# A change to a kernel

A Trainium2 kernel in raw Bass. Each change is traced through the code before it is run; then its result is given, and at the end why.

## The inputs

From the reference program:

~~~python
kernel_name = 'mk_decoder_preln_d2_seqx_r4_2c236e'
~~~

The reference program's inputs, by name, type and shape:

~~~text
x: float32 [2, 1024, 256]
ctx_768: float32 [2, 64, 192]
mask_BxS2_bk0: bool [2, 64]
L0_attn_ln1_g: float32 [256]
L0_attn_ln1_b: float32 [256]
L0_attn_wq: float32 [256, 256]
L0_attn_wk: float32 [256, 256]
L0_attn_wv: float32 [256, 256]
L0_attn_wo: float32 [256, 256]
L0_attn_bo: float32 [256]
L0_attn_ln2_g: float32 [256]
L0_attn_ln2_b: float32 [256]
L0_attn_w_ff1: float32 [256, 1024]
L0_attn_b_ff1: float32 [1024]
L0_attn_w_ff2: float32 [1024, 256]
L0_attn_b_ff2: float32 [256]
L0_attn_w_d: float32 [256, 256]
L0_attn_b_d: float32 [256]
L0_xattn_ln_x_g: float32 [192]
L0_xattn_ln_x_b: float32 [192]
L0_xattn_ln_l_g: float32 [256]
L0_xattn_ln_l_b: float32 [256]
L0_xattn_qn_g: float32 [64]
L0_xattn_kn_g: float32 [64]
L0_xattn_Wq: float32 [256, 256]
L0_xattn_Wkv: float32 [512, 192]
L0_xattn_Wlkv: float32 [512, 256]
L0_xattn_Wo: float32 [256, 256]
L0_xattn_bo: float32 [256]
L0_ffn_wf: float32 [256, 256]
L0_ffn_uf: float32 [256, 256]
L0_ffn_bf: float32 [256]
L0_ffn_wi: float32 [256, 256]
L0_ffn_ui: float32 [256, 256]
L0_ffn_bi: float32 [256]
L0_ffn_wc: float32 [256, 256]
L0_ffn_uc: float32 [256, 256]
L0_ffn_bc: float32 [256]
L0_ffn_wo: float32 [256, 256]
L0_ffn_uo: float32 [256, 256]
L0_ffn_bo: float32 [256]
L0_ffn_in_c: float32 [256]
L1_attn_Wqkv: float32 [16, 256, 48]
L1_attn_bqkv: float32 [16, 48]
L1_attn_Wout: float32 [256, 256]
L1_attn_bout: float32 [256]
L1_xattn_wq: float32 [256, 256]
L1_xattn_bq: float32 [256]
L1_xattn_wk: float32 [192, 256]
L1_xattn_bk: float32 [256]
L1_xattn_wv: float32 [192, 256]
L1_xattn_bv: float32 [256]
L1_xattn_wo: float32 [256, 256]
L1_xattn_bo: float32 [256]
L1_ffn_router_w: float32 [256, 8]
L1_ffn_w0_kernel: float32 [8, 256, 1368]
L1_ffn_w1_kernel: float32 [8, 256, 1368]
L1_ffn_wo_kernel: float32 [8, 1368, 256]
~~~

## The kernel

This version passes the check below. Parts that the changes do not touch are left out, as marked.

~~~python
from contextlib import ExitStack
import concourse.bass as bass
from concourse import mybir
F32 = mybir.dt.float32
BF16 = mybir.dt.bfloat16
F32R = mybir.dt.float32r
U8 = mybir.dt.uint8
ALU = mybir.AluOpType
ACT = mybir.ActivationFunctionType
AX = mybir.AxisListType.X
P = 128
B, S, D = 2, 1024, 256
# ... lines 13 to 440 left out
def cross_attention_layer(nc, c):
    H, DH = 4, 64
# ... lines 443 to 448 left out
    with ExitStack() as ctx:
# ... lines 450 to 571 left out
        with nc.Fori(0, B) as b:
# ... lines 573 to 589 left out
            with nc.Block() as block:
                def rest_of(engine, t, high, rest, first, done):
                    for n in range(4):
# ... lines 593 to 595 left out
                        engine.tensor_tensor(rest[at], t[at], high[at].bitcast(F32), ALU.subtract).then_inc(done.sem)
# ... lines 597 to 601 left out
                def _(pe):
                    for name, base, first, done in (("x_wq", 0, 0, s["q_proj"]), ("x_wlkv", 4, 0, s["k_proj"])):
                        for m in range(FT):
                            for j in range(NCH):
# ... lines 606 to 608 left out
                                mm.then_inc(done.sem)
# ... lines 610 to 701 left out
                def _(act):
                    for n in range(8):
                        m, j = (n % 4) // 2, n % 2
                        done = s["q_proj"] if n < 4 else s["k_proj"]
                        act.wait_ge(*done(n % 4 + 1))
# ... lines 707 to 709 left out
                    for f, ready, done in ((ACT.Ln, s["ms_max"], s["ms_log"]), (ACT.Exp, s["ms_log"], s["inv"])):
                        for n in range(8):
# ... lines 712 to 714 left out
                            act.activation(half, half, f, scale=1.0 if f == ACT.Ln else -0.5).then_inc(done.sem)
# ... lines 716 to 855 left out
                                    pe.matmul(c.bank(n % 8), c.w(w, k, m * P, P), xn_all[:, k, bass.ds(b * S + j * CH, CH)],
                                              start=(k == 0), stop=False)
                                for k in range(FT):
                                    mm = pe.matmul(c.bank(n % 8), c.w(u, k, m * P, P), cell[:, k, j * CH:(j + 1) * CH],
                                                   start=False, stop=(k == 1))
                                mm.then_inc(s["gate_in"].sem)
                                n += 1
                @block.scalar
                def _(act):
                    n = 0
                    for j in range(NCH):
                        for m in range(FT):
                            for i, (_, _, bias) in enumerate(GATES):
                                act.wait_ge(*s["gate_in"](n + 1))
                                act.activation(gates[i][:, m, j * CH:(j + 1) * CH], c.bank(n % 8),
                                               ACT.Tanh if i == 2 else ACT.Sigmoid, bias=c.v(bias, m)).then_inc(s["gate"].sem)
                                n += 1
                @block.vector
                def _(dve):
                    f, i, g = gates
                    for j in range(NCH):
                        dve.wait_ge(*s["gate"](NG * FT * (j + 1)))
                        for m in range(FT):
                            at = lambda t: t[:, m, j * CH:(j + 1) * CH]
                            n = FT * j + m + 1
                            dve.tensor_tensor(at(fed), at(i), at(g), ALU.mult).then_inc(s["fed"].sem)
                            dve.tensor_tensor(at(cell), at(f), at(cell), ALU.mult).then_inc(s["kept"].sem)
                            dve.wait_ge(*s["fed"](n))
                            dve.wait_ge(*s["kept"](n))
                            dve.tensor_tensor(at(cell), at(cell), at(fed), ALU.add).then_inc(s["cell"].sem)
        with nc.Fori(0, B) as b:
            set_round(b, s2)
            with nc.Block() as block:
                @block.tensor
                def _(pe):
                    for m in range(FT):
                        for j in range(NCH):
                            for k in range(FT):
                                pe.matmul(c.bank(2 * m + j), c.w("f_wo", k, m * P, P), xn_all[:, k, bass.ds(b * S + j * CH, CH)],
                                          start=(k == 0), stop=False)
                            for k in range(FT):
                                mm = pe.matmul(c.bank(2 * m + j), c.w("f_uo", k, m * P, P), cell[:, k, j * CH:(j + 1) * CH],
                                               start=False, stop=(k == 1))
                            mm.then_inc(s2["o_done"].sem)
                @block.scalar
                def _(act):
                    for n in range(FT * NCH):
                        act.wait_ge(*s2["o_done"](n + 1))
                        m, j = divmod(n, NCH)
                        act.activation(fed[:, m, j * CH:(j + 1) * CH], c.bank(n), ACT.Tanh, bias=c.v("f_bo", m)).then_inc(s2["tanh"].sem)
                @block.vector
                def _(dve):
                    for n in range(FT * NCH):
                        dve.wait_ge(*s2["tanh"](n + 1))
                        m, j = divmod(n, NCH)
                        xs = c.xT[:, m, bass.ds(b * S + j * CH, CH)]
                        dve.tensor_tensor(xs, xs, fed[:, m, j * CH:(j + 1) * CH], ALU.add).then_inc(s2["x_done"].sem)
        clear_signals(nc, ln, s, s2, also=[first])
Q_PART = (0, 0, 0, 1, 1, 2)
K_PART = (0, 1, 2, 0, 1, 0)
QUAD = 4
def score_pieces():
    out = []
    for qi in range(TT):
        for half, first in enumerate(range(0, (qi + 1) * P, CH)):
            n = min(CH, (qi + 1) * P - first)
            per = min(QUAD, CH // n)
            out += [(qi, first, n, list(range(h, h + per)), half) for h in range(0, QUAD, per)]
    return out
def causal_attention_layer(nc, c):
    H, DH = 16, 16
    SCALE = DH ** -0.5
    QUADS = H // QUAD
    STEPS = B * QUADS
    HALVES = 2 * STEPS
    ROWS, SHIFT = len(Q_PART) * DH, 2
    LOADS = 2 * len(Q_PART) * 16
    PAD = 32
    RING = 16
    SCORES, TILES = 3, 4
# ... lines 936 to 942 stand in the diff
    width = lambda ki, half: (half + 1) * CH - max(ki * P, half * CH)
    pairs_upto = lambda hs: 6 * (hs // 2) + (2 if hs % 2 == 0 else 6)
    first_group = lambda hs: 2 * pairs_upto(hs - 1) if hs else 0
    def pieces_upto(hs):
# ... lines 947 to 963 stand in the diff
    assert upto[-1] == NPC * STEPS
    order = []
    for slot in range(-1, QUAD * len(groups)):
        for p in range(upto[slot] if slot >= 0 else 0, upto[slot + 1]):
            order.append(("piece", p))
            if turned_after(p) is not None:
                order.append(("shift", turned_after(p)))
        if slot >= 0:
            (hs, ki), x = groups[slot // QUAD], slot % QUAD
            if hs >= 1 and ki == 3 and x == 1:
                order.append(("out", hs - 1))
            if hs == 2 * QUADS + 1 and ki in (0, 2):
                order.append(("turn" if ki == 0 else "project", 0, x))
    order += [("out", HALVES - 1)] + [("turn", B - 1, x) for x in range(4)] + [("project", B - 1, x) for x in range(4)]
    nth = {what: n for n, what in enumerate(order)}
    with ExitStack() as ctx:
        norm_s = signals(nc, ctx, "bn", norm_signals())
        pr = signals(nc, ctx, "bp", dict(q_proj=4, k_proj=4, v_proj=4, q_raw=4, k_raw=4, v_copied=4))
        s = signals(nc, ctx, "b", dict(part=0, rest=0, last_part=0, stored=0, later_part=0, later_stored=0, ones=0, masks=0, k_ones=0,
                                       loaded0=0, loaded1=0, loaded2=0, shifted0=0, shifted1=0, made=0, read=0,
                                       max_step=0, parts=0, scored=0, expd=0, av=0, out_copied=0, inv=0))
        set_round(0, s)
        loaded = [s["loaded0"], s["loaded1"], s["loaded2"]]
        shifted = [s["shifted0"], s["shifted1"]]
        sb = lambda name, shape, dt=F32: ctx.enter_context(nc.sbuf_tensor(name, shape, dt))
        ident16 = sb("b_ident16", [P, P], BF16)
        future = sb("b_future", [P, P], BF16)
        past = sb("b_past", [P, P], BF16)
        q_parts = sb("b_q_parts", [P, 3, FT, S], BF16)
        k_parts = sb("b_k_parts", [P, 3, FT, S], BF16)
        q_stack = sb("b_q_stack", [P, 2, QUAD, S], BF16)
        k_stack = sb("b_k_stack", [P, 2, QUAD, S], BF16)
        mx = sb("b_mx", [P, 2, TT, QUAD])
        shift = sb("b_shift", [P, 2, 4, SHIFT * QUAD], BF16)
        stage = sb("b_stage", [SHIFT * QUAD, 2, CH], BF16)
        inv = sb("b_inv", [P, 2, 4, QUAD])
        q_dram = nc.dram_tensor("b_q_dram", (B, 3, D, S), BF16, kind="Internal").ap()
        k_dram = nc.dram_tensor("b_k_dram", (B, 3, D, S), BF16, kind="Internal").ap()
        xn_all = c.spent_weights()
        first = FT * T
        v_aug = c.weights[:, first:first + B * TT * H * PAD].rearrange("p (t h n) -> p t h n", t=B * TT, h=H)
        after = first + B * TT * H * PAD
        assert after + FT * S == c.mats["b_wq"][0] + FT * D
        spare = c.weights[:, 0:first].bitcast(BF16).rearrange("p (a h n) -> p a h n", a=2, h=QUAD)
        qs = [q_stack[:, 0], q_stack[:, 1], spare[:, 0]]
        ks = [k_stack[:, 0], k_stack[:, 1], spare[:, 1]]
        probs = [c.arena[:, i * CH:(i + 1) * CH] for i in range(RING)]
        o, ot = c.slot(4), c.slot(5)
        o_t = o.rearrange("p a n -> p (a n)").rearrange("p (t n) -> p t n", t=TT)
        heads_out = c.ln[:].rearrange("p a n -> p (a n)")[:, 0:CH]
        raw_of = ((c.slot(0), c.slot(1)),
                  (c.weights[:, after:after + FT * S].rearrange("p (m t) -> p m t", m=FT), c.slot(5)))
        norm_both(nc, c, norm_s, xn_all)
        score = lambda slot: c.bank(slot % SCORES)
        out_tile = c.bank(SCORES)
        ring_bank = lambda what: c.bank(SCORES + 1 + nth[what] % TILES)
        with nc.Block() as block:
            @block.sync
            def _(sync):
                def loads(n):
                    b, quad = divmod(n, QUADS)
                    a = n % 3
                    if n == 2:
                        pr["v_proj"].round = 1
                        sync.wait_ge(*pr["v_proj"](4))
                    if n >= 3:
                        sync.wait_ge(*s["scored"](QUAD * first_group(2 * (n - 2))))
                    by_head = lambda ap: ap.rearrange("(h d) n -> d h n", d=DH)
                    rows = slice(quad * QUAD * DH, (quad + 1) * QUAD * DH)
                    for r in range(len(Q_PART)):
                        sync.dma_start(qs[a][r * DH:(r + 1) * DH], by_head(q_dram[b, Q_PART[r], rows, :]))\
                            .then_inc(loaded[a].sem, 16)
                        sync.dma_start(ks[a][r * DH:(r + 1) * DH], by_head(k_dram[b, K_PART[r], rows, :]))\
                            .then_inc(loaded[a].sem, 16)
                def store(b, n, i, done):
                    dram, parts = ((q_dram, q_parts), (k_dram, k_parts))[n]
                    sync.dma_start(dram[b, i].rearrange("(m p) n -> p m n", p=P), parts[:, i, :, :]).then_inc(done.sem, 16)
                def keep_shift(hs):
                    _, _, half = part_of(hs)
                    sync.wait_ge(*s["read"](nth["shift", hs] + 1))
                    for i in range(SHIFT):
                        sync.dma_start(qs[hs // 2 % 3][ROWS + i:ROWS + i + 1, :, half * CH:(half + 1) * CH],
                                       stage[i * QUAD:(i + 1) * QUAD, hs % 2, :]).then_inc(shifted[hs % 2].sem, 16)
                for i in range(3):
                    for n in range(2):
                        sync.wait_ge(*(s["part"](2 * i + n + 1) if i < 2 else s["last_part"](n + 1)))
                        store(0, n, i, s["stored"])
                sync.wait_ge(*s["stored"](6 * 16))
                loads(0)
                loads(1)
                keep_shift(0)
                loads(2)
                for hs in range(1, HALVES):
                    keep_shift(hs)
                    if hs == 3:
                        for n in range(2):
# ... lines 1060 to 1069 stand in the diff
                pool.tensor_copy(ident16[:], c.ident[:])
                pool.memset(future[:], 0.0)
                pool.memset(past[:], 0.0).then_inc(s["masks"].sem)
                pool.wait_ge(*s["masks"](1))
                pool.affine_select(out=future[:], in_=future[:], compare_op=ALU.is_ge, fill=NEG, base=0,
                                   pattern=[[-1, P]], channel_multiplier=1)
                pool.affine_select(out=past[:], in_=past[:], compare_op=ALU.is_ge, fill=NEG, base=0,
                                   pattern=[[1, P]], channel_multiplier=-1).then_inc(s["masks"].sem)
                pool.wait_ge(*s["masks"](2))
                pool.memset(k_stack[ROWS:ROWS + SHIFT, :, :, :], 1.0).then_inc(s["k_ones"].sem)
                pr["v_proj"].round = pr["q_raw"].round = pr["k_raw"].round = 1
                pool.wait_ge(*pr["v_proj"](4))
                pool.wait_ge(*s["k_ones"](1))
                pool.memset(ks[2][ROWS:ROWS + SHIFT], 1.0).then_inc(s["k_ones"].sem)
                pool.wait_ge(*s["stored"](6 * 16))
                pool.wait_ge(*s["k_ones"](2))
                for n, (raw, parts, ready) in enumerate(((raw_of[1][0], q_parts, pr["q_raw"]), (raw_of[1][1], k_parts, pr["k_raw"]))):
                    pool.wait_ge(*ready(4))
                    pool.tensor_copy(parts[:, 0, :, :], raw).then_inc(s["later_part"].sem)
                    pool.wait_ge(*s["later_part"](4 * n + 1))
                    pool.tensor_tensor(raw, raw, parts[:, 0, :, :], ALU.subtract).then_inc(s["later_part"].sem)
                    pool.wait_ge(*s["later_part"](4 * n + 2))
                    pool.tensor_copy(parts[:, 1, :, :], raw).then_inc(s["later_part"].sem)
                    pool.wait_ge(*s["later_part"](4 * n + 3))
                    pool.tensor_tensor(parts[:, 2, :, :], raw, parts[:, 1, :, :], ALU.subtract).then_inc(s["later_part"].sem)
            @block.tensor
            def _(pe):
                for b in range(B):
                    set_round(b, pr)
                    xn = lambda k, first, n: xn_all[:, k, b * S + first:b * S + first + n]
                    for name, base, done in (("b_wq", 0, pr["q_proj"]), ("b_wk", 4, pr["k_proj"])):
                        for n in range(4):
                            m, j = divmod(n, NCH)
                            if b:
                                pe.wait_ge(*pr["k_raw" if base else "v_copied"](n + 1 - 4))
                            for k in range(FT):
                                mm = pe.matmul(c.bank(base + n), c.w(name, k, m * P, P), xn(k, j * CH, CH),
                                               start=(k == 0), stop=(k == 1))
                            mm.then_inc(done.sem)
                    for t2 in range(4):
                        pe.wait_ge(*pr["q_raw"](t2 + 1))
                        for t in (0, 1):
                            for k in range(FT):
                                mm = pe.matmul(c.bank(t2)[:, t * D:(t + 1) * D], xn(k, (2 * t2 + t) * P, P),
                                               c.w("b_wv", k, 0, D), start=(k == 0), stop=(k == 1))
                        mm.then_inc(pr["v_proj"].sem)
                def tile(what):
                    n = nth[what]
                    if n >= TILES:
                        pe.wait_ge(*s["read"](n - TILES + 1))
                    return ring_bank(what)
                def piece(p):
                    n, i = divmod(p, NPC)
                    qi, first, keys, heads, _ = pieces[i]
                    if i == 0:
                        pe.wait_ge(*loaded[n % 3](LOADS * (n // 3 + 1)))
                    bank = tile(("piece", p))
                    diagonal = first + keys == (qi + 1) * P
                    for x, h in enumerate(heads):
                        mm = pe.matmul(bank[:, x * keys:(x + 1) * keys], qs[n % 3][0:ROWS, h, qi * P:(qi + 1) * P],
                                       ks[n % 3][0:ROWS, h, first:first + keys], start=True, stop=not diagonal)
                        if diagonal:
                            mm = pe.matmul(bank[:, (x + 1) * keys - P:(x + 1) * keys], ident16[:], future[:], start=False, stop=True)
                    mm.then_inc(s["made"].sem)
                def turn_shift(hs):
                    rows = tile(("shift", hs))[0:SHIFT * QUAD, :].bitcast(BF16)
                    pe.wait_ge(*s["parts"](hs + 1))
                    for t in range(4):
                        mm = pe.transpose(rows[:, t * P:(t + 1) * P], shift[:, hs % 2, t, :], ident16[:])
                    mm.then_inc(s["made"].sem)
                def scores(slot):
                    (hs, ki), h = groups[slot // QUAD], slot % QUAD
                    a, half = hs // 2 % 3, hs % 2
                    if ki == 0 and h == 0:
                        pe.wait_ge(*shifted[hs % 2](SHIFT * 16 * (hs // 2 + 1)))
                    if slot >= SCORES:
                        pe.wait_ge(*s["expd"](slot - SCORES + 1))
                    q0, n = max(ki * P, half * CH), width(ki, half)
                    diagonal = ki >= 4 * half
                    mm = pe.matmul(score(slot)[:, 0:n], ks[a][0:ROWS + SHIFT, h, ki * P:(ki + 1) * P],
# ... lines 1150 to 1172 left out
                def turn_batch(b, x):
                    m, half = divmod(x, 2)
                    bank = tile(("turn", b, x))
                    pe.wait_ge(*s["read"](nth["out", 2 * QUADS * (b + 1) - 1] + 1))
# ... lines 1177 to 1195 left out
                more_pieces(0, upto[0])
                for slot in range(QUAD * len(groups)):
                    (hs, ki), x = groups[slot // QUAD], slot % QUAD
                    scores(slot)
                    more_pieces(upto[slot], upto[slot + 1])
# ... lines 1201 to 1204 left out
                    if hs == 2 * QUADS + 1 and ki == 0:
                        turn_batch(0, x)
                    if hs == 2 * QUADS + 1 and ki == 2:
# ... lines 1208 to 1215 left out
            def _(act):
                for b in range(B):
                    set_round(b, pr)
                    for t, bias, ready, done, base in ((raw_of[b][0], "b_bq", pr["q_proj"], pr["q_raw"], 0),
                                                       (raw_of[b][1], "b_bk", pr["k_proj"], pr["k_raw"], 4)):
                        for n in range(4):
                            m, j = divmod(n, NCH)
                            act.wait_ge(*ready(n + 1))
                            act.activation(t[:, m, j * CH:(j + 1) * CH], c.bank(base + n), ACT.Identity, bias=c.v(bias, m))\
                               .then_inc(done.sem)
# ... lines 1226 to 1252 left out
            def _(dve):
# ... lines 1254 to 1271 left out
                def reduce(p):
                    qi, _, keys, heads, part = pieces[p % NPC]
# ... lines 1274 to 1277 left out
                def split_shift(hs):
                    half = hs % 2
                    of = mx[:, 0, 4 * half:4 * half + 4, :]
                    done = 3 * (hs // 2) + half
                    dve.wait_ge(*s["read"](nth["piece", pieces_upto(hs) - 1] + 1))
                    if half:
                        dve.tensor_tensor(of, of, mx[:, 1, 4:TT, :], ALU.max).then_inc(s["max_step"].sem)
                        dve.wait_ge(*s["max_step"](done + 1))
                    part = lambda i: shift[:, hs % 2, :, i * QUAD:(i + 1) * QUAD]
                    dve.tensor_scalar(part(0), of, -1.0, None, ALU.mult).then_inc(s["max_step"].sem)
                    dve.wait_ge(*s["max_step"](done + 1 + half))
# ... lines 1289 to 1312 left out
                def more_pieces(first, last):
                    for p in range(first, last):
                        reduce(p)
                        for hs in range(HALVES):
                            if p == pieces_upto(hs) - 1:
# ... lines 1318 to 1320 left out
                more_pieces(0, upto[0])
                for slot in range(QUAD * len(groups)):
                    (hs, ki), x = groups[slot // QUAD], slot % QUAD
                    more_pieces(upto[slot], upto[slot + 1])
                    if hs >= 1 and ki == 3 and x == 1:
                        norm(hs - 1)
                    if hs == 2 * QUADS + 1 and ki == 0:
                        add_bias(0, x)
                    if hs == 2 * QUADS + 1 and ki == 2:
# ... lines 1330 to 1336 left out
def context_attention_layer(nc, c):
    H, DH = 16, 16
# ... lines 1339 to 1561 left out
def expert_layer(nc, c):
# ... lines 1563 to 1568 left out
    with ExitStack() as ctx:
# ... lines 1570 to 1588 left out
        before = sb("m_before", [P, P])
# ... lines 1590 to 1650 left out
        def prepare(dve, ex, done, sig):
# ... lines 1652 to 1655 left out
            def step(f):
                def go():
                    n[0] += 1
                    f().then_inc(sig.sem)
                    dve.wait_ge(*sig(5 * done + n[0]))
# ... lines 1661 to 1767 left out
        def expert_round(rd, load):
            with nc.Block() as block:
# ... lines 1770 to 1786 left out
                def _(pe):
# ... lines 1788 to 1794 left out
                    for i in range(2):
# ... lines 1796 to 1812 left out
                        for h in range(HT):
                            n = HT * i + h
                            for w, base, free, done in ((0, 0, e["gelu"], e["w0_done"]), (1, 2, e["hidden"], e["w1_done"])):
# ... lines 1816 to 1823 left out
                                mm.then_inc(done.sem)
# ... lines 1825 to 1995 left out
~~~

## The check

Each version is built for the chip and then run in the instruction-level simulator with its race detector on. The run must end, and the outputs must be finite and agree with the reference within bounds. A version can fail by a data race, a semaphore race, a deadlock, NaN or inf, wrong values, a read of memory that it has not written, or a refusal by the build. The simulator fills memory that was never written with NaN and refuses most reads of bytes that still belong to an earlier tile.

## Change 1, to the kernel above

~~~diff
--- before.py
+++ after.py
@@ -936,7 +936,7 @@
     pieces = score_pieces()
     NPC = len(pieces)
     NPC_0 = sum(qi < 4 for qi, *_ in pieces)
-    LATER = 3
+    LATER = 6
     def part_of(hs):
         return hs // 2 // QUADS, hs // 2 % QUADS, hs % 2
     groups = [(hs, ki) for hs in range(HALVES) for ki in range(4 * (hs % 2) + 4)]
@@ -947,17 +947,17 @@
         return NPC * (hs // 2) + (NPC_0 if hs % 2 == 0 else NPC)
     def turned_after(p):
         for hs in range(HALVES):
-            if p == min(pieces_upto(hs) + LATER, NPC * STEPS) - 1:
+            if p == min(pieces_upto(hs) + (LATER if hs else 1), NPC * STEPS) - 1:
                 return hs
         return None
     def count_pieces():
         size = [len(heads) * n / CH for _, _, n, heads, _ in pieces] * STEPS
         sums = [sum(size[:i + 1]) for i in range(len(size))]
-        upto, done = [pieces_upto(0) + LATER], 0.0
+        upto, done = [pieces_upto(0) + 1], 0.0
         for hs, ki in groups:
             for x in range(QUAD):
                 done += width(ki, hs % 2) / CH
-                aim = 12 + 3 * done if done < 11 else done + 34
+                aim = 11 + 3.5 * done if done < 10 else done + 36
                 upto.append(max(upto[-1], sum(a <= aim for a in sums)))
         return upto
     upto = count_pieces()
@@ -1060,10 +1060,10 @@
                             sync.wait_ge(*s["later_part"](4 * (n + 1)))
                             for i in range(3):
                                 store(1, n, i, s["later_stored"])
-                    if hs % 2 == 1 and hs // 2 + 3 <= STEPS - 1 and hs >= 1:
-                        if hs // 2 + 3 == QUADS:
+                    if hs % 2 == 1 and 3 <= hs // 2 + 2 < STEPS:
+                        if hs // 2 + 2 == QUADS:
                             sync.wait_ge(*s["later_stored"](6 * 16))
-                        loads(hs // 2 + 3)
+                        loads(hs // 2 + 2)
             @block.gpsimd
             def _(pool):
                 pool.memset(v_aug, 1.0).then_inc(s["ones"].sem)
~~~

### Trace

**Step 1. The diff, hunk by hunk.**
- `LATER = 3` becomes `6`: it moves the place in `order` of `("shift", hs)` for hs 1 to 14, and so `nth`, the ring banks and the `read`/`made` values.
- `turned_after` uses 1 instead of `LATER` for hs 0; `upto[0]` becomes `pieces_upto(0) + 1`; `aim` becomes `11 + 3.5 * done` below 10, then `done + 36`.
- In the sync queue, `loads(hs // 2 + 2)` replaces `loads(hs // 2 + 3)`: it touches `qs`, `ks`, `loaded`, and the `later_stored` wait.

**Step 2. Sizes.** TT is 8, CH 512, STEPS 8, HALVES 16. Pieces by qi are 1, 2, 4, 4, 5, 6, 8, 8, so NPC_0 = 11 and NPC = 38. Their sizes in CH units are 1, 2, 3, 4 (10) and 5, 6, 7, 8 (26), so 36 a step. Score widths also come to 10 for half 0 and 26 for half 1. A step has 12 groups and 48 slots. The last `done` is 288, its aim 324, and the piece sums end at 288; `assert upto[-1] == NPC * STEPS` holds with 304. All sizes are quarters, so the sums are exact.

**Step 3. Is every shift turned before the scores that wait for it?** `scores` does `pe.wait_ge(*shifted[hs % 2](SHIFT * 16 * (hs // 2 + 1)))` at the first slot of hs.
- hs 0: turned after piece 11; `upto[0]` = 12 emits pieces 0 to 11 before slot 0. Met, with nothing to spare.
- hs 1: turned after piece 38+6-1 = 43. Its scores start at done = 10, where the aim is 46: step 0 (36) plus 10 units, 49 pieces. Met.
- hs 2: piece 54; at done 36 the aim is 72, 76 pieces. Met.
- hs 3: piece 81; at done 46 the aim is 82, 87 pieces. Met.
- hs 15: piece min(310, 304)-1 = 303; at done 262 the aim is 298, all 304. Met.

An odd hs in step n needs index 38(n+1)+5 and has up to 38(n+1)+10. No PE self-block arises here.

**Step 4. Do two shifts fall on one piece, which `turned_after` would lose?** The indices are 11, 43, 54, 81, ..., 271, 282, 303; all differ. `split_shift(hs)` runs at piece `pieces_upto(hs) - 1`, which is 10 for hs 0, before the turn at 11. For hs 15 both fall on 303, as `min` already made them before the change; the order inside lines 1318 to 1320 is left out, as are PE's `more_pieces` lines. They are taken to ask `turned_after`.

**Step 5. Does the sync queue deadlock on the later loads?** The new sequence is loads 0, 1, keep 0, loads 2, keep 1, 2, 3, the hs 3 stores, loads 3, keep 4, 5, loads 4, ..., keep 11, loads 7, keep 12 to 15. The condition `3 <= hs // 2 + 2 < STEPS` gives odd hs from 3 to 11, loads 3 to 7, each once.

`loads(3)` waits for `scored` 4 * 12 = 48, the end of step 0. That needs keep 0 and keep 1, both earlier. Step 3's pieces begin when 109 ≤ done + 36, at done ≥ 73, after 48 scores and after shift 3 (piece 81). In general `loads(n)` needs step n-3 scored (done 36(n-2)) and shift 2n-3 (done about 36(n-2)+5.25); step n's pieces come at done ≥ 36(n-1)+1. `keep_shift(2n-2)`, now behind `loads(n)`, is wanted at done 36(n-1), also later. The last, `loads(7)`, waits for step 4 scored, whereas step 7's pieces begin at done 217. No cycle.

**Step 6. Does the `later_stored` wait still guard batch 1?** `hs // 2 + 2 == QUADS` is true at hs 5, `loads(4)`, the first with b = 1. The six batch 1 stores are issued at hs 3, earlier in the queue. The wait for 96 covers all six. Closed.

**Step 7. Are slots overwritten while still read?** `loads(3)` overwrites `qs[0]`, `ks[0]`. Its `scored` wait covers step 0's scores; step 0's pieces precede its half 1 scores on PE, where the Trainium skill's TensorE page has matmuls start and complete in program order. `keep_shift(6)` writes rows 96 and 97 of `qs[0]`, and it follows `loads(3)` in the sync queue, whose wait has passed. For step 7, `keep_shift(14)` follows `loads(7)`. The order survives the later placement.

**Step 8. Did the old early loads carry an order that is now lost?** Before, keep 2 followed `loads(3)`, so step 0 was scored first; now keep 2 and keep 3 do not. Two things are to be checked here.

First, `shifted[hs % 2]` is shared by hs 0 and 2: can keep 2's increments meet PE's wait for 32? The skill's DMA page warns that two DMAs in flight on one semaphore can do this. `keep_shift(2)` begins with `sync.wait_ge(*s["read"](nth["shift", 2] + 1))`. Shift 2 follows piece 54, whose sum is 52, so it is emitted after done ≥ 16, later in PE order than slot 0, which holds the wait for 32. The read of shift 2 needs that transpose made. So the wait has passed. hs 3: piece 81, sum 77.25, done ≥ 41.25, while hs 1's wait is at 10. hs 2n: done ≥ 36(n-1)+16 against 36(n-1). hs 15: done ≥ 252 against hs 13's 226. Ordered in every case.

Second, `stage[:, hs % 2]` is refilled for hs while keep hs-2 may be reading: the same PE wait shows hs-2's DMAs complete before shift hs is made. `shift[:, hs % 2]` is rewritten by `split_shift(hs)` 38 pieces after `split_shift(hs - 2)`, well past the turn of hs-2 at plus 6 (plus 1 for hs 0) and its read.

**Step 9. Are the ones in `ks[2]` still ordered before step 2's scores?** A direct PE wait is not printed. The old order had `loads(4)` (waiting for `later_stored`) before keep 4. Now keep 4 no longer follows that wait, but it follows `sync.wait_ge(*s["later_part"](4 * (n + 1)))` at hs 3, and Pool raises `later_part` only after `pool.wait_ge(*s["k_ones"](2))`. So `shifted[0]` for hs 4 still implies them. It holds.

**Step 10. `loaded` counts.** LOADS is 192. `loads(3)` on `loaded0` follows 48 scores, hence PE's wait for 192. `loads(2)` waits for `v_proj` as before, and step 2's pieces come at done ≥ 37. Closed.

**Step 11. Ring and vector order.** Each tile waits for `read(n - TILES + 1)`, with n from `nth`. DVE walks the same `upto` (`more_pieces(upto[slot], upto[slot + 1])`, then `norm`, then `add_bias`), as `order` does, so counts and banks move together. Shift 0 now has nth 12, bank 4; it waits for `read(9)`. `turn_batch(0, x)` at hs 9 needs out 7, emitted in hs 8. The shorter lead of one piece at hs 0 costs only time. `mx` is read in `split_shift`, whose place is unchanged.

**Step 12. Weighing.** No printed line yields a fault. The riskiest new access is keep 2 and keep 3 issued ahead of `loads(3)`, on shared `shifted` and `stage`; it is closed by the `read` wait in `keep_shift` together with the PE order of the shift turn behind the earlier `shifted` wait. What remains is the left-out piece and shift-read lines. The forecast is a pass.

Verdict before the run: it passes the check (chance of passing: 88 in 100).

### Result

The version passed the check. It also gave the right result on a Trainium2 chip.

## Why change 1 passed

A near version deadlocked:

~~~text
DeadlockException: Deadlock detected!
simulate(): machine quiescent with 17 timeline(s) still parked — deadlock:
  core 0 I-4598: parked on SemWait { wait: SyncWait { sync_type: semaphore, id: 149, ant_name: Some("b_read"), wait_mode: sem_ge_imm, wait_value: Some(46), wait_reg: None }, receive_overhead_ns: 0 }
  core 0 I-5041: parked on SemWait { wait: SyncWait { sync_type: semaphore, id: 151, ant_name: Some("b_shifted1"), wait_mode: sem_ge_imm, wait_value: Some(32), wait_reg: None }, receive_overhead_ns: 12 }
[cut]
~~~

From that version to this one:

~~~diff
--- before.py
+++ after.py
@@ -958,5 +958,5 @@
             for x in range(QUAD):
                 done += width(ki, hs % 2) / CH
-                aim = 11 + 3 * done if done < 12 else done + 36
+                aim = 11 + 3.5 * done if done < 10 else done + 36
                 upto.append(max(upto[-1], sum(a <= aim for a in sums)))
         return upto
~~~

The tight place is the first score of hs 1. There PE waits `shifted[hs % 2](SHIFT * 16 * (hs // 2 + 1))`, 32 on `b_shifted1`. `keep_shift(1)` is the first to raise it, by 2 * 16, after `s["read"](nth["shift", 1] + 1)`; the later odd `keep_shift` calls stand behind it in the sync queue. With `LATER = 6` the turn of shift 1 follows piece 43, so 44 pieces must be issued before that score.

Four groups of hs 0 bring `done` to 10. This version's `done < 10` is then false, so the aim is 46: 36 for step 0 and 10 more, 49 pieces. Piece 43 is among them.

The near version's aim at that point is 11 + 3 * 10 = 41. Five units of step 1 hold the pieces of 1, 1, 1, 0.75 and 0.75; the next reaches 5.25. So pieces stop at piece 42, 43 in all, and the turn of shift 1 stands behind the score that waits for it on PE's own queue.

The message fits exactly: `b_read` 46 is 44 pieces, shift 0 and shift 1, likely the sync queue in `keep_shift(1)`; `b_shifted1` 32 is likely PE. The changed `aim` line is the only difference. The rule comes from the code: an in-order queue cannot wait for its own later instruction.

The trace in hindsight. Step 3 decided it: aim 46 and 49 pieces at done 10, against the 44 needed. Step 12 named the early keep 2 and keep 3 as the riskiest access, while the near run shows that the supply of pieces for shift 1 was the tight edge; step 3 had closed it. Steps 4 and 12 rest on left-out piece and shift-read lines. The pass settles the doubt about the order inside those lines for this program, and shows that no race was reported on the shared `shifted` and `stage` accesses. The chip run gave the right result as well.

To carry over. When a change moves a turn later in the piece stream or alters the pacing formula, recount the pieces issued before each score that waits for that turn, the first half 1 above all, since one piece short deadlocks PE on itself.
